# A change to a kernel

A Trainium2 kernel in raw Bass. Each change is traced through the code before it is run; then its result is given, and at the end why.

## The inputs

The reference program's inputs, by name, type and shape:

~~~text
x: float32 [32, 64, 1024]
cond_128: float32 [32, 128]
L0_cond_W0: float32 [128, 128]
L0_cond_b0: float32 [128]
L0_cond_W1: float32 [128, 128]
L0_cond_b1: float32 [128]
L0_cond_W2: float32 [128, 8]
L0_cond_b2: float32 [8]
L0_cond_weight: float32 [8, 64, 64, 1]
L0_cond_bias_k: float32 [8, 64]
L0_ffn_W_base: float32 [1024, 1024]
L0_ffn_gate_W: float32 [8, 1024]
L0_ffn_A: float32 [8, 8, 1024]
L0_ffn_B: float32 [8, 1024, 8]
~~~

## The kernel

This version passes the check below.

~~~python
import concourse.bass as bass
from concourse import mybir
from contextlib import ExitStack
F32 = mybir.dt.float32
F32R = mybir.dt.float32r
U32 = mybir.dt.uint32
I32 = mybir.dt.int32
ACT = mybir.ActivationFunctionType
ALU = mybir.AluOpType
AX = mybir.AxisListType
P = 128
BATCH, CH, D = 32, 64, 1024
TOK = BATCH * CH
TILES = TOK // P
PAIRS = TILES // 2
KC = D // P
K = 8
E, R = 8, 8
ER = E * R
SCALING = 2.0
HID = 128
GZ = E + ER
OG = P // K // 2
NG = CH // OG
REP = P // K
AGG_BANK = 2
G = 3
WIDTH = [364, 366, 366]
FIRST = [0, 364, 730]
NCOL = GZ + D
assert sum(WIDTH) == NCOL
SKIP = [GZ, 0, 0]
OUT0 = [0, WIDTH[0] - GZ, WIDTH[0] - GZ + WIDTH[1]]
OUTN = [WIDTH[0] - GZ, WIDTH[1], WIDTH[2]]
C_EMB, C_W0, C_W1, C_W2 = 0, 32, 160, 288
C_B0, C_B1, C_B2 = 296, 297, 298
C_MLP = 306
C_BK = 306
C_WL = C_BK + P
C_ALL = C_WL + NG * P
PC = 2
PIECES = G * KC // PC
PER_G = KC // PC
def build(nc, x, xt, wext, bt, small, out):
    x_t = x.rearrange("b c h -> (b c) h").rearrange("(t p) h -> t p h", p=P)
    out_t = out.rearrange("b c h -> (b c) h").rearrange("(t p) h -> t p h", p=P)
    with ExitStack() as ctx:
        def sb(name, shape, dt=F32):
            return ctx.enter_context(nc.sbuf_tensor(name, shape, dt))
        def ps(name):
            return ctx.enter_context(nc.psum_tensor(name, [P, 512], F32))
        def sem(name):
            return ctx.enter_context(nc.semaphore(name))
        w_raw = sb("w_raw", [P, KC * NCOL])
        w_hi = sb("w_hi", [P, KC * NCOL], F32R)
        w_lo = sb("w_lo", [P, KC * NCOL], F32R)
        fold = sb("fold", [P, PC * max(WIDTH)])
        w_part = sb("w_part", [P, NCOL])
        part_hi = sb("part_hi", [P, NCOL], F32R)
        part_lo = sb("part_lo", [P, NCOL], F32R)
        w_sum = sb("w_sum", [P, NCOL])
        b_hi = sb("b_hi", [P, D], F32R)
        b_lo = sb("b_lo", [P, D], F32R)
        xt_raw = sb("xt_raw", [P, 2, D])
        xt_hi = sb("xt_hi", [P, 2, D], F32R)
        xt_lo = sb("xt_lo", [P, 2, D], F32R)
        x_nat = sb("x_nat", [P, 2, D])
        z_hi = sb("z_hi", [P, NCOL], F32R)
        z_lo = sb("z_lo", [P, NCOL], F32R)
        out_sb = sb("out_sb", [P, 2, D])
        agg = sb("agg", [P, TILES, CH])
        blk_hi = sb("blk_hi", [P, 2, P], F32R)
        blk_lo = sb("blk_lo", [P, 2, P], F32R)
        bias = sb("bias", [P, TILES])
        par = sb("par", [P, C_ALL])
        act_g = sb("act_g", [P, 2, BATCH])
        ones = sb("ones", [1, BATCH])
        ones_r = sb("ones_r", [P, P], F32R)
        att_max = sb("att_max", [BATCH, 1])
        att_exp = sb("att_exp", [BATCH, K])
        att_sum = sb("att_sum", [BATCH, 1])
        att_inv = sb("att_inv", [BATCH, 1])
        att_rep = sb("att_rep", [BATCH, REP, K])
        att_t = sb("att_t", [P, BATCH])
        att_diag = sb("att_diag", [P, OG, TILES])
        ident32 = sb("ident32", [BATCH, BATCH])
        group_mask = sb("group_mask", [P, REP])
        ident = sb("ident", [P, P])
        ident_r = sb("ident_r", [P, P], F32R)
        expert_i = sb("expert_i", [P, E], I32)
        expert_no = sb("expert_no", [P, E])
        logits = sb("logits", [P, E])
        z_a = sb("z_a", [P, ER])
        top = sb("top", [P, 8])
        top_at = sb("top_at", [P, 8], U32)
        onehot = sb("onehot", [P, 2, E])
        ratio = sb("ratio", [P, 1])
        denom = sb("denom", [P, 1])
        weight = sb("weight", [P, 2])
        gate_a = sb("gate_a", [P, E])
        gate = sb("gate", [P, E])
        lora = sb("lora", [P, ER])
        lora_split = sb("lora_split", [P, 2, ER], F32R)
        lora_t = sb("lora_t", [P, P], F32R)
        z_ps = [ps(f"z_ps{g}") for g in range(G)]
        o_ps = [ps(f"o_ps{g}") for g in range(G)]
        t_ps = ps("t_ps")
        s_ps = ps("s_ps")
        mlp_loaded = sem("mlp_loaded")
        par_loaded = sem("par_loaded")
        bt_loaded = sem("bt_loaded")
        x0_loaded = [sem("x0_loaded_first"), sem("x0_loaded_second")]
        xt_loaded = [sem("xt_loaded_even"), sem("xt_loaded_odd")]
        xn_loaded = [sem("xn_loaded_even"), sem("xn_loaded_odd")]
        w_loaded = [sem(f"w_loaded{n}") for n in range(PIECES)]
        out_stored = [sem("out_stored_even"), sem("out_stored_odd")]
        consts = sem("consts")
        ones_ready = sem("ones_ready")
        zeros_ready = sem("zeros_ready")
        expert_ready = sem("expert_ready")
        ident_ready = sem("ident_ready")
        mlp_mm = sem("mlp_mm")
        mlp_g = sem("mlp_g")
        att_step = sem("att_step")
        att_exped = sem("att_exped")
        att_mm = sem("att_mm")
        diag_ready = sem("diag_ready")
        bias_mm = sem("bias_mm")
        bias_ready = sem("bias_ready")
        agg_mm = sem("agg_mm")
        agg_ready = sem("agg_ready")
        w0_hi_ready = sem("w0_hi_ready")
        w_hi_ready = sem("w_hi_ready")
        w_lo_ready = sem("w_lo_ready")
        fold_step = sem("fold_step")
        part_hi_ready = sem("part_hi_ready")
        part_lo_ready = sem("part_lo_ready")
        sum_mm = sem("sum_mm")
        sum_ready = sem("sum_ready")
        b_hi_ready = sem("b_hi_ready")
        b_lo_ready = sem("b_lo_ready")
        x_hi_ready = sem("x_hi_ready")
        x_lo_ready = sem("x_lo_ready")
        x0_hi_ready = sem("x0_hi_ready")
        x01_lo_ready = sem("x01_lo_ready")
        x_biased = sem("x_biased")
        z_done = sem("z_done")
        z_hi_ready = sem("z_hi_ready")
        z_lo_ready = sem("z_lo_ready")
        blk_hi_ready = sem("blk_hi_ready")
        blk_lo_ready = sem("blk_lo_ready")
        o_done = sem("o_done")
        gate_step = sem("gate_step")
        ratio_ready = sem("ratio_ready")
        lora_t_mm = sem("lora_t_mm")
        lora_t_ready = sem("lora_t_ready")
        main_done = sem("main_done")
        evacuated = sem("evacuated")
        GATE_STEPS = 13
        def w_cols(w, g, k):
            at = KC * FIRST[g] + k * WIDTH[g]
            return w[:, at:at + WIDTH[g]]
        def piece(w, n):
            g, q = n // PER_G, n % PER_G
            at = KC * FIRST[g] + q * PC * WIDTH[g]
            return w[:, at:at + PC * WIDTH[g]]
        def x_half(half):
            return slice(half * D // 2, (half + 1) * D // 2)
        def z_cols(z, g):
            return z[:, FIRST[g]:FIRST[g] + WIDTH[g]]
        block = ctx.enter_context(nc.Block())
        @block.sync
        def _(sp):
            def load_xt(t, parity):
                sp.dma_start(xt_raw[:, parity, :], xt[t]).then_inc(xt_loaded[parity], 16)
            def load_xn(t, parity):
                sp.dma_start(x_nat[:, parity, :], x_t[t]).then_inc(xn_loaded[parity], 16)
            sp.dma_start(par[:, 0:C_MLP], small[:, 0:C_MLP]).then_inc(mlp_loaded, 16)
            for n in range(PIECES):
                if n < 2:
                    cols = x_half(n)
                    sp.dma_start(xt_raw[:, 0, cols], xt[0][:, cols]).then_inc(x0_loaded[n], 16)
                sp.dma_start(piece(w_raw, n), piece(wext, n)).then_inc(w_loaded[n], 16)
                if n == PER_G - 1:
                    sp.dma_start(par[:, C_MLP:C_ALL], small[:, C_MLP:C_ALL]).then_inc(par_loaded, 16)
            load_xt(1, 1)
            for half in range(2):
                sp.dma_start(out_sb[half * ER:(half + 1) * ER, 0, :], bt).then_inc(bt_loaded, 16)
            load_xn(0, 0)
            load_xn(1, 1)
            for t in range(2):
                sp.wait_ge(x01_lo_ready, 2 * (t + 1))
                load_xt(t + 2, t)
            def step(j, parity, load_t=True, load=True):
                t = 2 * j + parity
                if load_t:
                    sp.wait_ge(x_lo_ready, t - 2)
                    load_xt(t + 1, 1 - parity)
                sp.wait_ge(evacuated, G * t)
                sp.dma_start(out_t[t - 1], out_sb[:, 1 - parity, :]).then_inc(out_stored[1 - parity], 16)
                if load:
                    load_xn(t + 1, 1 - parity)
            step(0, 1, load_t=False)
            step(1, 0, load_t=False)
            step(1, 1)
            with sp.Fori(2, PAIRS - 1) as j:
                step(j, 0)
                step(j, 1)
            step(PAIRS - 1, 0)
            step(PAIRS - 1, 1, load_t=False, load=False)
            for g in range(G):
                sp.wait_ge(evacuated, G * (TILES - 1) + g + 1)
                cols = slice(OUT0[g], OUT0[g] + OUTN[g])
                sp.dma_start(out_t[TILES - 1][:, cols], out_sb[:, 1, cols]).then_inc(out_stored[1], 16)
            sp.wait_ge(out_stored[0], PAIRS * 16)
            sp.wait_ge(out_stored[1], (PAIRS - 1 + G) * 16)
        @block.gpsimd
        def _(pool):
            nc.gpsimd.memset(ones[:, :], 1.0).then_inc(consts, 1)
            nc.gpsimd.memset(ones_r[:, :].bitcast(F32), 1.0).then_inc(ones_ready, 1)
            nc.gpsimd.memset(ident32[:, :], 0.0).then_inc(consts, 1)
            nc.gpsimd.memset(group_mask[:, :], 1.0).then_inc(consts, 1)
            nc.gpsimd.memset(ident[:, :], 0.0).then_inc(consts, 1)
            nc.gpsimd.memset(blk_hi[:, :, :].bitcast(U32), 0).then_inc(zeros_ready, 1)
            nc.gpsimd.memset(blk_lo[:, :, :].bitcast(U32), 0).then_inc(zeros_ready, 1)
            pool.wait_ge(consts, 4)
            nc.gpsimd.affine_select(out=ident32[:, :], in_=ident32[:, :], compare_op=ALU.not_equal, fill=1.0,
                                    base=0, pattern=[[-1, BATCH]], channel_multiplier=1).then_inc(consts, 1)
            nc.gpsimd.affine_select(out=group_mask[:, :], in_=group_mask[:, :], compare_op=ALU.is_ge, fill=0.0,
                                    base=0, pattern=[[-K, REP]], channel_multiplier=1).then_inc(consts, 1)
            pool.wait_ge(consts, 6)
            nc.gpsimd.affine_select(out=group_mask[:, :], in_=group_mask[:, :], compare_op=ALU.is_ge, fill=0.0,
                                    base=K - 1, pattern=[[K, REP]], channel_multiplier=-1).then_inc(consts, 1)
            nc.gpsimd.affine_select(out=ident[:, :], in_=ident[:, :], compare_op=ALU.not_equal, fill=1.0,
                                    base=0, pattern=[[-1, P]], channel_multiplier=1).then_inc(consts, 1)
            nc.gpsimd.iota(expert_i[:, :], pattern=[[1, E]], base=0, channel_multiplier=0).then_inc(consts, 1)
            pool.wait_ge(consts, 9)
            nc.gpsimd.tensor_copy(expert_no[:, :], expert_i[:, :]).then_inc(expert_ready, 1)
            def x_low(t, parity):
                pool.wait_ge(x_hi_ready, t)
                nc.gpsimd.tensor_tensor(xt_lo[:, parity, :], xt_raw[:, parity, :],
                                        xt_hi[:, parity, :].bitcast(F32), ALU.subtract).then_inc(x_lo_ready, 1)
            def fold_group(g):
                width = PC * WIDTH[g]
                n0 = PER_G * g
                pool.wait_ge(w_loaded[n0], 16)
                for q in range(1, PER_G):
                    pool.wait_ge(w_loaded[n0 + q], 16)
                    if q > 1:
                        pool.wait_ge(fold_step, n0 + q - 1)
                    nc.gpsimd.tensor_tensor(fold[:, 0:width], piece(w_raw, n0) if q == 1 else fold[:, 0:width],
                                            piece(w_raw, n0 + q), ALU.add).then_inc(fold_step, 1)
                pool.wait_ge(fold_step, n0 + PER_G - 1)
                nc.gpsimd.tensor_tensor(z_cols(w_part, g), fold[:, 0:WIDTH[g]], fold[:, WIDTH[g]:width],
                                        ALU.add).then_inc(fold_step, 1)
                pool.wait_ge(part_hi_ready, g + 1)
                nc.gpsimd.tensor_tensor(z_cols(part_lo, g), z_cols(w_part, g), z_cols(part_hi, g).bitcast(F32),
                                        ALU.subtract).then_inc(part_lo_ready, 1)
            for g in range(G):
                fold_group(g)
            with pool.Fori(1, PAIRS) as j:
                x_low(2 * j, 0)
                x_low(2 * j + 1, 1)
        @block.scalar
        def _(act):
            def x_high(j, parity, first=False):
                t = 2 * j + parity
                act.wait_ge(xt_loaded[parity], (j + parity) * 16)
                if not first:
                    act.wait_ge(z_done, G * (t - 1))
                nc.scalar.activation(xt_hi[:, parity, :], xt_raw[:, parity, :], ACT.Copy).then_inc(x_hi_ready, 1)
            def w_high(n):
                act.wait_ge(w_loaded[n], 16)
                nc.scalar.activation(piece(w_hi, n), piece(w_raw, n), ACT.Copy).then_inc(w_hi_ready, 1)
            def z_high(t, g, first=False):
                act.wait_ge(z_done, G * t + g + 1)
                if not first:
                    act.wait_ge(o_done, G * (t - 1) + g + 1)
                nc.scalar.activation(z_cols(z_hi, g), z_ps[g][:, 0:WIDTH[g]], ACT.Copy).then_inc(z_hi_ready, 1)
            def block_high(t, parity, first=False):
                if not first:
                    act.wait_ge(o_done, G * (t - 1))
                for s in range(2):
                    rows = slice(CH * s, CH * (s + 1))
                    nc.scalar.activation(blk_hi[rows, parity, rows],
                                         agg[rows, bass.ds(t, 1), :].rearrange("p t c -> p (t c)"),
                                         ACT.Copy).then_inc(blk_hi_ready, 1)
            def part_high(g):
                act.wait_ge(fold_step, PER_G * (g + 1))
                nc.scalar.activation(z_cols(part_hi, g), z_cols(w_part, g), ACT.Copy).then_inc(part_hi_ready, 1)
            def sum_copy(g):
                act.wait_ge(sum_mm, g + 1)
                nc.scalar.activation(z_cols(w_sum, g), s_ps[:, 0:WIDTH[g]], ACT.Copy).then_inc(sum_ready, 1)
            def step(j, parity, last=False):
                t = 2 * j + parity
                z_high(t - 1, 2)
                act.wait_ge(lora_t_mm, t)
                nc.scalar.activation(lora_t[:, :], t_ps[:, 0:P], ACT.Copy).then_inc(lora_t_ready, 1)
                if not last:
                    x_high(j + parity, 1 - parity)
                z_high(t, 0)
                block_high(t, parity)
                if last:
                    ratio_exp(t)
                    z_high(t, 1)
                else:
                    z_high(t, 1)
                    ratio_exp(t)
            def ratio_exp(t):
                act.wait_ge(gate_step, GATE_STEPS * t + 3)
                nc.scalar.activation(ratio[:, 0:1], top[:, 0:1], ACT.Exp, bias=top[:, 1:2],
                                     scale=-1.0).then_inc(ratio_ready, 1)
            nc.scalar.preload_act_table(ACT.Gelu)
            act.wait_ge(mlp_loaded, 16)
            for layer, at in ((0, C_B0), (1, C_B1)):
                act.wait_ge(mlp_mm, layer + 1)
                nc.scalar.activation(act_g[:, layer, :], s_ps[:, BATCH * layer:BATCH * (layer + 1)], ACT.Gelu,
                                     bias=par[:, at:at + 1]).then_inc(mlp_g, 1)
            nc.scalar.preload_act_table(ACT.Exp)
            w_high(1)
            act.wait_ge(att_step, 1)
            nc.scalar.activation(att_exp[:, :], s_ps[0:BATCH, 64:64 + K], ACT.Exp, bias=att_max[:, 0:1],
                                 accum_out=att_sum[:, 0:1]).then_inc(att_exped, 1)
            w_high(2)
            w_high(3)
            w_high(4)
            w_high(5)
            z_high(0, 0, first=True)
            for g in range(NG // AGG_BANK):
                act.wait_ge(agg_mm, g + 1)
                n = AGG_BANK * OG
                src = (o_ps + [t_ps])[g][:, 0:n * TILES].rearrange("p (o t) -> p t o", o=n)
                nc.scalar.activation(agg[:, :, n * g:n * (g + 1)], src, ACT.Copy).then_inc(agg_ready, 1)
                if g < PER_G - 2:
                    w_high(PER_G + g + 2)
                if g == 2:
                    part_high(0)
            act.wait_ge(zeros_ready, 2)
            act.wait_ge(agg_ready, NG // AGG_BANK)
            block_high(0, 0, first=True)
            for n in range(2 * PER_G, PIECES):
                w_high(n)
                if n == 2 * PER_G + 2:
                    z_high(0, 1, first=True)
            sum_copy(0)
            x_high(0, 1, first=True)
            act.wait_ge(consts, 8)
            nc.scalar.activation(ident_r[:, :], ident[:, :], ACT.Copy).then_inc(ident_ready, 1)
            ratio_exp(0)
            part_high(1)
            act.wait_ge(bt_loaded, 32)
            nc.scalar.activation(b_hi[:, :], out_sb[:, 0, :], ACT.Copy).then_inc(b_hi_ready, 1)
            z_high(0, 2, first=True)
            act.wait_ge(lora_t_mm, 1)
            nc.scalar.activation(lora_t[:, :], t_ps[:, 0:P], ACT.Copy).then_inc(lora_t_ready, 1)
            sum_copy(1)
            x_high(1, 0)
            block_high(1, 1, first=True)
            z_high(1, 0)
            part_high(2)
            z_high(1, 1)
            ratio_exp(1)
            sum_copy(2)
            with act.Fori(1, PAIRS - 1) as j:
                step(j, 0)
                step(j, 1)
            step(PAIRS - 1, 0)
            step(PAIRS - 1, 1, last=True)
            act.wait_ge(lora_t_mm, TILES)
            nc.scalar.activation(lora_t[:, :], t_ps[:, 0:P], ACT.Copy).then_inc(lora_t_ready, 1)
            z_high(TILES - 1, 2)
        @block.vector
        def _(dve):
            def x_low(t, half):
                cols = x_half(half)
                nc.vector.tensor_tensor(xt_lo[:, t, cols], xt_raw[:, t, cols],
                                        xt_hi[:, t, cols].bitcast(F32), ALU.subtract).then_inc(x01_lo_ready, 1)
            def w_low(n):
                dve.wait_ge(w0_hi_ready if n == 0 else w_hi_ready, max(n, 1))
                nc.vector.tensor_tensor(piece(w_lo, n), piece(w_raw, n), piece(w_hi, n).bitcast(F32),
                                        ALU.subtract).then_inc(w_lo_ready, 1)
            def z_low(t, g):
                dve.wait_ge(z_hi_ready, G * t + g + 1)
                nc.vector.tensor_tensor(z_cols(z_lo, g), z_ps[g][:, 0:WIDTH[g]], z_cols(z_hi, g).bitcast(F32),
                                        ALU.subtract).then_inc(z_lo_ready, 1)
            def block_low(t, parity):
                dve.wait_ge(blk_hi_ready, 2 * t + 2)
                for s in range(2):
                    rows = slice(CH * s, CH * (s + 1))
                    nc.vector.tensor_tensor(blk_lo[rows, parity, rows],
                                            agg[rows, bass.ds(t, 1), :].rearrange("p t c -> p (t c)"),
                                            blk_hi[rows, parity, rows].bitcast(F32),
                                            ALU.subtract).then_inc(blk_lo_ready, 1)
            def x_bias(j, parity, cols=slice(0, D)):
                t = 2 * j + parity
                dve.wait_ge(xn_loaded[parity], (j + 1) * 16)
                nc.vector.scalar_tensor_tensor(x_nat[:, parity, cols], w_sum[:, GZ + cols.start:GZ + cols.stop],
                                               bias[:, bass.ds(t, 1)], x_nat[:, parity, cols],
                                               ALU.mult, ALU.add).then_inc(x_biased, 1)
            def gating(t):
                base = GATE_STEPS * t
                dve.wait_ge(o_done, G * t + 1)
                nc.vector.scalar_tensor_tensor(logits[:, :], w_sum[:, 0:E], bias[:, bass.ds(t, 1)],
                                               o_ps[0][:, 0:E], ALU.mult, ALU.add).then_inc(gate_step, 1)
                dve.wait_ge(gate_step, base + 1)
                nc.vector.scalar_tensor_tensor(z_a[:, :], w_sum[:, E:GZ], bias[:, bass.ds(t, 1)],
                                               o_ps[0][:, E:GZ], ALU.mult, ALU.add).then_inc(gate_step, 1)
                nc.vector.max(top[:, :], logits[:, :]).then_inc(gate_step, 1)
                dve.wait_ge(ratio_ready, t + 1)
                nc.vector.tensor_scalar(denom[:, :], ratio[:, :], 1.0, 1.0 / SCALING,
                                        ALU.add, ALU.mult).then_inc(gate_step, 1)
                nc.vector.max_index(top_at[:, :], top[:, :], logits[:, :]).then_inc(gate_step, 1)
                dve.wait_ge(gate_step, base + 4)
                nc.vector.reciprocal(weight[:, 0:1], denom[:, :]).then_inc(gate_step, 1)
                dve.wait_ge(gate_step, base + 5)
                nc.vector.tensor_tensor(onehot[:, :, :], expert_no[:, None, :].to_broadcast([P, 2, E]),
                                        top_at[:, 0:2, None].to_broadcast([P, 2, E]),
                                        ALU.is_equal).then_inc(gate_step, 1)
                dve.wait_ge(gate_step, base + 6)
                nc.vector.tensor_tensor(weight[:, 1:2], weight[:, 0:1], ratio[:, :],
                                        ALU.mult).then_inc(gate_step, 1)
                dve.wait_ge(gate_step, base + 7)
                nc.vector.tensor_scalar(gate_a[:, :], onehot[:, 0, :], weight[:, 0:1], None,
                                        ALU.mult).then_inc(gate_step, 1)
                dve.wait_ge(gate_step, base + 9)
                nc.vector.scalar_tensor_tensor(gate[:, :], onehot[:, 1, :], weight[:, 1:2], gate_a[:, :],
                                               ALU.mult, ALU.add).then_inc(gate_step, 1)
                dve.wait_ge(gate_step, base + 10)
                nc.vector.tensor_tensor(lora[:, :].rearrange("p (e r) -> p e r", r=R),
                                        z_a[:, :].rearrange("p (e r) -> p e r", r=R),
                                        gate[:, :, None].to_broadcast([P, E, R]),
                                        ALU.mult).then_inc(gate_step, 1)
                dve.wait_ge(gate_step, base + 11)
                nc.vector.tensor_copy(lora_split[:, 0, :], lora[:, :]).then_inc(gate_step, 1)
                dve.wait_ge(gate_step, base + 12)
                nc.vector.tensor_tensor(lora_split[:, 1, :], lora[:, :], lora_split[:, 0, :].bitcast(F32),
                                        ALU.subtract).then_inc(gate_step, 1)
            def add_out(j, parity, first=False, groups=range(G)):
                t = 2 * j + parity
                dve.wait_ge(x_biased, t + G)
                if not first:
                    dve.wait_ge(out_stored[parity], j * 16)
                for g in groups:
                    cols = slice(OUT0[g], OUT0[g] + OUTN[g])
                    dve.wait_ge(main_done, G * t + g + 1)
                    nc.vector.tensor_tensor(out_sb[:, parity, cols], o_ps[g][:, SKIP[g]:SKIP[g] + OUTN[g]],
                                            x_nat[:, parity, cols], ALU.add).then_inc(evacuated, 1)
            def step(j, parity, early=False, last=False):
                t = 2 * j + parity
                z_low(t - 1, 2)
                x_bias(j, parity)
                z_low(t, 0)
                block_low(t, parity)
                add_out(j - 1 + parity, 1 - parity, first=early)
                if last:
                    gating(t)
                    z_low(t, 1)
                else:
                    z_low(t, 1)
                    gating(t)
            def x0_high(half):
                cols = x_half(half)
                dve.wait_ge(x0_loaded[half], 16)
                nc.vector.tensor_copy(xt_hi[:, 0, cols], xt_raw[:, 0, cols]).then_inc(x0_hi_ready, 1)
                dve.wait_ge(x0_hi_ready, half + 1)
            x0_high(0)
            x_low(0, 0)
            dve.wait_ge(w_loaded[0], 16)
            nc.vector.tensor_copy(piece(w_hi, 0), piece(w_raw, 0)).then_inc(w0_hi_ready, 1)
            w_low(0)
            dve.wait_ge(mlp_mm, 3)
            nc.vector.tensor_reduce(att_max[:, 0:1], s_ps[0:BATCH, 64:64 + K], AX.X, ALU.max,
                                    negate=True).then_inc(att_step, 1)
            x0_high(1)
            x_low(0, 1)
            w_low(1)
            dve.wait_ge(att_exped, 1)
            nc.vector.reciprocal(att_inv[:, :], att_sum[:, :]).then_inc(att_step, 1)
            dve.wait_ge(att_step, 2)
            nc.vector.tensor_scalar(att_rep[:, :, :], att_exp[:, None, :].to_broadcast([BATCH, REP, K]),
                                    att_inv[:, 0:1], None, ALU.mult).then_inc(att_step, 1)
            w_low(2)
            w_low(3)
            dve.wait_ge(att_mm, 1)
            nc.vector.tensor_copy(att_t[:, :], s_ps[:, 96:96 + BATCH]).then_inc(att_step, 1)
            dve.wait_ge(att_step, 4)
            dve.wait_ge(consts, 7)
            for s in range(2):
                rows = slice(CH * s, CH * (s + 1))
                att_s = att_t[rows, :].rearrange("p (t s) -> p t s", s=2)[:, :, s]
                nc.vector.tensor_tensor(att_diag[rows, :, :],
                                        group_mask[rows, OG * s:OG * (s + 1), None].to_broadcast([CH, OG, TILES]),
                                        att_s[:, None, :].to_broadcast([CH, OG, TILES]),
                                        ALU.mult).then_inc(diag_ready, 1)
            w_low(PER_G)
            dve.wait_ge(bias_mm, 1)
            for s in range(2):
                rows = slice(CH * s, CH * (s + 1))
                src = s_ps[rows, 128:128 + BATCH].rearrange("p (t s) -> p t s", s=2)[:, :, s]
                nc.vector.tensor_copy(bias[rows, :], src).then_inc(bias_ready, 1)
            z_low(0, 0)
            for n in range(PER_G + 1, 2 * PER_G):
                w_low(n)
            block_low(0, 0)
            for n in range(2 * PER_G, PIECES):
                w_low(n)
                if n == 2 * PER_G + 2:
                    z_low(0, 1)
            dve.wait_ge(x_hi_ready, 1)
            x_low(1, 0)
            x_low(1, 1)
            dve.wait_ge(expert_ready, 1)
            dve.wait_ge(bias_ready, 2)
            dve.wait_ge(sum_ready, 1)
            gating(0)
            dve.wait_ge(b_hi_ready, 1)
            nc.vector.tensor_tensor(b_lo[:, :], out_sb[:, 0, :], b_hi[:, :].bitcast(F32),
                                    ALU.subtract).then_inc(b_lo_ready, 1)
            def first_tile_out(g):
                cols = slice(OUT0[g], OUT0[g] + OUTN[g])
                dve.wait_ge(sum_ready, g + 1)
                x_bias(0, 0, cols)
                dve.wait_ge(x_biased, g + 1)
                dve.wait_ge(main_done, g + 1)
                nc.vector.tensor_tensor(out_sb[:, 0, cols], o_ps[g][:, SKIP[g]:SKIP[g] + OUTN[g]],
                                        x_nat[:, 0, cols], ALU.add).then_inc(evacuated, 1)
            z_low(0, 2)
            block_low(1, 1)
            z_low(1, 0)
            first_tile_out(0)
            first_tile_out(1)
            z_low(1, 1)
            gating(1)
            first_tile_out(2)
            x_bias(0, 1)
            step(1, 0, early=True)
            step(1, 1)
            with dve.Fori(2, PAIRS - 1) as j:
                step(j, 0)
                step(j, 1)
            step(PAIRS - 1, 0)
            step(PAIRS - 1, 1, last=True)
            add_out(PAIRS - 1, 1, groups=range(1))
            z_low(TILES - 1, G - 1)
            add_out(PAIRS - 1, 1, groups=range(1, G - 1))
            cols = slice(OUT0[G - 1], D)
            dve.wait_ge(o_done, G * TILES)
            nc.vector.tensor_tensor(out_sb[:, 1, cols], o_ps[G - 1][:, 0:WIDTH[G - 1]], x_nat[:, 1, cols],
                                    ALU.add).then_inc(evacuated, 1)
        @block.tensor
        def _(pe):
            def z_group(t, parity, g, chunks=range(KC), by_piece=False, bank_free=False):
                if not bank_free:
                    pe.wait_ge(z_lo_ready, G * (t - 1) + g + 1)
                for k in chunks:
                    if by_piece and k % PC == 0:
                        pe.wait_ge(w_lo_ready, PER_G * g + k // PC + 1)
                    hi = xt_hi[:, parity, k * P:(k + 1) * P]
                    lo = xt_lo[:, parity, k * P:(k + 1) * P]
                    dst = z_ps[g][:, 0:WIDTH[g]]
                    nc.tensor.matmul(dst, hi, w_cols(w_hi, g, k), start=(k == 0), stop=False)
                    nc.tensor.matmul(dst, hi, w_cols(w_lo, g, k), start=False, stop=False)
                    last = nc.tensor.matmul(dst, lo, w_cols(w_hi, g, k), start=False, stop=(k == KC - 1))
                if k == KC - 1:
                    last.then_inc(z_done, 1)
            def o_group(t, parity, g, bank_free=False, start=True):
                pe.wait_ge(z_hi_ready, G * t + g + 1)
                if g == 0:
                    pe.wait_ge(blk_lo_ready, 2 * (t + 1))
                if not bank_free:
                    pe.wait_ge(evacuated, G * (t - 1) + g + 1)
                dst = o_ps[g][:, 0:WIDTH[g]]
                nc.tensor.matmul(dst, blk_hi[:, parity, :], z_cols(z_hi, g), start=start, stop=False,
                                 skip_group_check=True)
                nc.tensor.matmul(dst, blk_lo[:, parity, :], z_cols(z_hi, g), start=False, stop=False,
                                 skip_group_check=True)
                pe.wait_ge(z_lo_ready, G * t + g + 1)
                nc.tensor.matmul(dst, blk_hi[:, parity, :], z_cols(z_lo, g), start=False, stop=not start,
                                 skip_group_check=True).then_inc(o_done, 1)
            def lora_groups(t, groups=range(G)):
                pe.wait_ge(lora_t_ready, t + 1)
                for g in groups:
                    cols = slice(OUT0[g], OUT0[g] + OUTN[g])
                    dst = o_ps[g][:, SKIP[g]:SKIP[g] + OUTN[g]]
                    nc.tensor.matmul(dst, lora_t[:, :], b_hi[:, cols], start=False, stop=False,
                                     skip_group_check=True)
                    nc.tensor.matmul(dst, lora_t[:, :], b_lo[:, cols], start=False, stop=True,
                                     skip_group_check=True).then_inc(main_done, 1)
            def transpose_lora(t):
                pe.wait_ge(gate_step, GATE_STEPS * (t + 1))
                nc.tensor.matmul(t_ps[:, 0:P], lora_split[:, :, :].rearrange("p a c -> p (a c)"), ident_r[:, :],
                                 start=True, stop=True).then_inc(lora_t_mm, 1)
            def step(j, parity):
                t = 2 * j + parity
                pe.wait_ge(x_lo_ready, t - 1)
                z_group(t, parity, 0)
                o_group(t - 1, 1 - parity, 2)
                lora_groups(t - 1)
                z_group(t, parity, 1)
                o_group(t, parity, 0)
                z_group(t, parity, 2)
                o_group(t, parity, 1)
                transpose_lora(t)
            def row_sums(g):
                if g > 0:
                    pe.wait_ge(sum_ready, g)
                pe.wait_ge(part_lo_ready, g + 1)
                nc.tensor.matmul(s_ps[:, 0:WIDTH[g]], ones_r[:, :], z_cols(part_hi, g), start=True, stop=False)
                nc.tensor.matmul(s_ps[:, 0:WIDTH[g]], ones_r[:, :], z_cols(part_lo, g),
                                 start=False, stop=True).then_inc(sum_mm, 1)
            def warm(n):
                for _ in range(n):
                    nc.tensor.matmul(t_ps[:, :], ones_r[:, :], ones_r[:, None, :].to_broadcast([P, 4, P]),
                                     start=True, stop=True)
            pe.wait_ge(ones_ready, 1)
            warm(5)
            pe.wait_ge(mlp_loaded, 16)
            nc.tensor.matmul(s_ps[:, 0:BATCH], par[:, C_W0:C_W0 + HID], par[:, C_EMB:C_EMB + BATCH],
                             start=True, stop=True).then_inc(mlp_mm, 1)
            warm(1)
            pe.wait_ge(mlp_g, 1)
            nc.tensor.matmul(s_ps[:, BATCH:2 * BATCH], par[:, C_W1:C_W1 + HID], act_g[:, 0, :],
                             start=True, stop=True).then_inc(mlp_mm, 1)
            warm(2)
            pe.wait_ge(mlp_g, 2)
            pe.wait_ge(consts, 1)
            nc.tensor.matmul(s_ps[0:BATCH, 64:64 + K], act_g[:, 1, :], par[:, C_W2:C_W2 + K],
                             start=True, stop=False)
            nc.tensor.matmul(s_ps[0:BATCH, 64:64 + K], ones[:, :], par[0:1, C_B2:C_B2 + K],
                             start=False, stop=True).then_inc(mlp_mm, 1)
            warm(1)
            pe.wait_ge(x01_lo_ready, 1)
            z_group(0, 0, 0, chunks=range(PC + 1), by_piece=True, bank_free=True)
            pe.wait_ge(att_step, 3)
            pe.wait_ge(consts, 5)
            nc.tensor.matmul(s_ps[:, 96:96 + BATCH], att_rep[:, :, :].rearrange("b o k -> b (o k)"),
                             ident32[:, :], start=True, stop=True).then_inc(att_mm, 1)
            z_group(0, 0, 0, chunks=range(PC + 1, KC // 2), by_piece=True, bank_free=True)
            pe.wait_ge(x01_lo_ready, 2)
            z_group(0, 0, 0, chunks=range(KC // 2, KC), by_piece=True, bank_free=True)
            pe.wait_ge(att_step, 4)
            pe.wait_ge(par_loaded, 16)
            nc.tensor.matmul(s_ps[:, 128:128 + BATCH], par[0:K, C_BK:C_BK + P], att_t[0:K, :],
                             start=True, stop=True).then_inc(bias_mm, 1)
            pe.wait_ge(diag_ready, 2)
            for g in range(NG):
                bank = (o_ps + [t_ps])[g // AGG_BANK]
                at = g % AGG_BANK * OG * TILES
                mm = nc.tensor.matmul(bank[:, at:at + OG * TILES], par[:, C_WL + P * g:C_WL + P * (g + 1)],
                                      att_diag[:, :, :].rearrange("p o t -> p (o t)"), start=True, stop=True)
                if g % AGG_BANK == AGG_BANK - 1:
                    mm.then_inc(agg_mm, 1)
            z_group(0, 0, 1, by_piece=True, bank_free=True)
            pe.wait_ge(bias_ready, 2)
            row_sums(0)
            pe.wait_ge(agg_ready, NG // AGG_BANK)
            o_group(0, 0, 0, bank_free=True)
            z_group(0, 0, 2, by_piece=True, bank_free=True)
            o_group(0, 0, 1, bank_free=True)
            pe.wait_ge(x01_lo_ready, 4)
            z_group(1, 1, 0, chunks=range(KC - 2))
            pe.wait_ge(ident_ready, 1)
            transpose_lora(0)
            row_sums(1)
            z_group(1, 1, 0, chunks=range(KC - 2, KC), bank_free=True)
            o_group(0, 0, 2, bank_free=True)
            pe.wait_ge(b_lo_ready, 1)
            lora_groups(0)
            z_group(1, 1, 1)
            o_group(1, 1, 0)
            z_group(1, 1, 2, chunks=range(KC // 2))
            row_sums(2)
            z_group(1, 1, 2, chunks=range(KC // 2, KC), bank_free=True)
            o_group(1, 1, 1)
            transpose_lora(1)
            with pe.Fori(1, PAIRS - 1) as j:
                step(j, 0)
                step(j, 1)
            step(PAIRS - 1, 0)
            t = TILES - 1
            pe.wait_ge(x_lo_ready, t - 1)
            z_group(t, 1, 0)
            o_group(t - 1, 0, 2)
            lora_groups(t - 1)
            z_group(t, 1, 1, chunks=range(KC // 2))
            o_group(t, 1, 0)
            z_group(t, 1, 1, chunks=range(KC // 2, KC), bank_free=True)
            z_group(t, 1, 2, chunks=range(KC // 2))
            o_group(t, 1, 1)
            transpose_lora(t)
            z_group(t, 1, 2, chunks=range(KC // 2, KC), bank_free=True)
            lora_groups(t, groups=range(G - 1))
            pe.wait_ge(evacuated, G * t)
            dst = o_ps[G - 1][:, 0:WIDTH[G - 1]]
            nc.tensor.matmul(dst, lora_t[:, :], b_hi[:, OUT0[G - 1]:D], start=True, stop=False,
                             skip_group_check=True)
            nc.tensor.matmul(dst, lora_t[:, :], b_lo[:, OUT0[G - 1]:D], start=False, stop=False,
                             skip_group_check=True)
            o_group(t, 1, G - 1, start=False)
def kernel(**inputs):
    import numpy as np
    import concourse.bacc as bacc
    from concourse import mybir as mb
    from concourse.bass_utils import run_bass_kernel_spmd
    a = {k: np.asarray(v) for k, v in inputs.items()}
    wt = np.concatenate([a["L0_ffn_gate_W"], a["L0_ffn_A"].reshape(ER, D), a["L0_ffn_W_base"]], axis=0).T
    wt = wt.reshape(KC, P, NCOL).transpose(1, 0, 2)
    wext = np.concatenate([wt[:, :, f:f + n].reshape(P, KC * n) for f, n in zip(FIRST, WIDTH)], axis=1)
    bt = a["L0_ffn_B"].transpose(0, 2, 1).reshape(ER, D)
    small = np.zeros((P, C_ALL), np.float32)
    small[:, C_EMB:C_EMB + BATCH] = a["cond_128"].T
    small[:, C_W0:C_W0 + HID] = a["L0_cond_W0"]
    small[:, C_W1:C_W1 + HID] = a["L0_cond_W1"]
    small[:, C_W2:C_W2 + K] = a["L0_cond_W2"]
    small[:, C_B0] = a["L0_cond_b0"]
    small[:, C_B1] = a["L0_cond_b1"]
    small[0, C_B2:C_B2 + K] = a["L0_cond_b2"]
    for s in range(2):
        small[0:K, C_BK + CH * s:C_BK + CH * (s + 1)] = a["L0_cond_bias_k"]
    wl = a["L0_cond_weight"].reshape(K, NG, OG, CH).transpose(2, 0, 1, 3).reshape(CH, NG, CH)
    for s in range(2):
        view = small[CH * s:CH * (s + 1), C_WL:C_ALL]
        for g in range(NG):
            view[:, P * g + CH * s:P * g + CH * (s + 1)] = wl[:, g]
    xt = a["x"].reshape(TILES, P, KC, P).transpose(0, 3, 2, 1).reshape(TILES, P, D)
    nc = bacc.Bacc("TRN2", target_bir_lowering=False, num_devices=1)
    arrays = {"x_in": a["x"], "xt_in": xt, "wext_in": wext, "bt_in": bt, "small_in": small}
    arrays = {k: np.ascontiguousarray(v) for k, v in arrays.items()}
    aps = [nc.dram_tensor(k, v.shape, mb.dt.from_np(v.dtype), kind="ExternalInput").ap() for k, v in arrays.items()]
    out = nc.dram_tensor("out_0", (BATCH, CH, D), mb.dt.float32, kind="ExternalOutput").ap()
    build(nc, *aps, out)
    r = run_bass_kernel_spmd(nc, [arrays], core_ids=[0])
    return r.results[0]["out_0"]
~~~

## The check

Each version is built for the chip and then run in the instruction-level simulator with its race detector on. The run must end, and the outputs must be finite and agree with the reference within bounds. A version can fail by a data race, a semaphore race, a deadlock, NaN or inf, wrong values, a read of memory that it has not written, or a refusal by the build. The simulator fills memory that was never written with NaN and refuses most reads of bytes that still belong to an earlier tile. The race detector takes semaphore waits and drains, with what follows from them, as order. Queue order serves between TensorE's matmuls and transposes, except in the row-tile case below; on another engine it does not order a compute instruction's write after an earlier compute instruction's read, whatever the distance. It also counts as data races, when nothing orders them, two engines on one PSUM bank and 32-partition quadrant, reads included; two matmuls from different row tiles of one tiling mode into one bank and quadrant; and two Pool instructions in which different Q7 cores both read or both write the same 16 partitions, the cores being counted from each operand's start partition. A wait on an engine's compute instruction covers its earlier compute instructions. Most reads of SBUF or PSUM bytes last written under another tensor's name are refused, padding included.

## Change 1, to the kernel above

~~~diff
--- before.py
+++ after.py
@@ -24,6 +24,7 @@
 NG = CH // OG
 REP = P // K
 AGG_BANK = 2
+GS = 160
 G = 3
 WIDTH = [364, 366, 366]
 FIRST = [0, 364, 730]
@@ -55,6 +56,7 @@
         w_hi = sb("w_hi", [P, KC * NCOL], F32R)
         w_lo = sb("w_lo", [P, KC * NCOL], F32R)
         fold = sb("fold", [P, PC * max(WIDTH)])
+        g_part = sb("g_part", [P, GZ])
         w_part = sb("w_part", [P, NCOL])
         part_hi = sb("part_hi", [P, NCOL], F32R)
         part_lo = sb("part_lo", [P, NCOL], F32R)
@@ -76,6 +78,7 @@
         act_g = sb("act_g", [P, 2, BATCH])
         ones = sb("ones", [1, BATCH])
         ones_r = sb("ones_r", [P, P], F32R)
+        ones_32 = sb("ones_32", [P, P])
         att_max = sb("att_max", [BATCH, 1])
         att_exp = sb("att_exp", [BATCH, K])
         att_sum = sb("att_sum", [BATCH, 1])
@@ -116,6 +119,7 @@
         out_stored = [sem("out_stored_even"), sem("out_stored_odd")]
         consts = sem("consts")
         ones_ready = sem("ones_ready")
+        ones32_ready = sem("ones32_ready")
         zeros_ready = sem("zeros_ready")
         expert_ready = sem("expert_ready")
         ident_ready = sem("ident_ready")
@@ -132,6 +136,10 @@
         w0_hi_ready = sem("w0_hi_ready")
         w_hi_ready = sem("w_hi_ready")
         w_lo_ready = sem("w_lo_ready")
+        g_part_ready = sem("g_part_ready")
+        g_sum_mm = sem("g_sum_mm")
+        g_sum_ready = sem("g_sum_ready")
+        late_biased = sem("late_biased")
         fold_step = sem("fold_step")
         part_hi_ready = sem("part_hi_ready")
         part_lo_ready = sem("part_lo_ready")
@@ -191,17 +199,21 @@
             for t in range(2):
                 sp.wait_ge(x01_lo_ready, 2 * (t + 1))
                 load_xt(t + 2, t)
-            def step(j, parity, load_t=True, load=True):
+            def step(j, parity, load_t=True, load=True, keep=False):
                 t = 2 * j + parity
                 if load_t:
                     sp.wait_ge(x_lo_ready, t - 2)
                     load_xt(t + 1, 1 - parity)
                 sp.wait_ge(evacuated, G * t)
-                sp.dma_start(out_t[t - 1], out_sb[:, 1 - parity, :]).then_inc(out_stored[1 - parity], 16)
+                if not keep:
+                    sp.dma_start(out_t[t - 1], out_sb[:, 1 - parity, :]).then_inc(out_stored[1 - parity], 16)
                 if load:
                     load_xn(t + 1, 1 - parity)
-            step(0, 1, load_t=False)
-            step(1, 0, load_t=False)
+            step(0, 1, load_t=False, keep=True)
+            step(1, 0, load_t=False, keep=True)
+            for t in range(2):
+                sp.wait_ge(late_biased, t + 1)
+                sp.dma_start(out_t[t], out_sb[:, t, :]).then_inc(out_stored[t], 16)
             step(1, 1)
             with sp.Fori(2, PAIRS - 1) as j:
                 step(j, 0)
@@ -221,6 +233,7 @@
             nc.gpsimd.memset(ident32[:, :], 0.0).then_inc(consts, 1)
             nc.gpsimd.memset(group_mask[:, :], 1.0).then_inc(consts, 1)
             nc.gpsimd.memset(ident[:, :], 0.0).then_inc(consts, 1)
+            nc.gpsimd.memset(ones_32[:, :], 1.0).then_inc(ones32_ready, 1)
             nc.gpsimd.memset(blk_hi[:, :, :].bitcast(U32), 0).then_inc(zeros_ready, 1)
             nc.gpsimd.memset(blk_lo[:, :, :].bitcast(U32), 0).then_inc(zeros_ready, 1)
             pool.wait_ge(consts, 4)
@@ -256,6 +269,7 @@
                 pool.wait_ge(part_hi_ready, g + 1)
                 nc.gpsimd.tensor_tensor(z_cols(part_lo, g), z_cols(w_part, g), z_cols(part_hi, g).bitcast(F32),
                                         ALU.subtract).then_inc(part_lo_ready, 1)
+            pool.wait_ge(w_lo_ready, PIECES)
             for g in range(G):
                 fold_group(g)
             with pool.Fori(1, PAIRS) as j:
@@ -290,16 +304,21 @@
                 nc.scalar.activation(z_cols(part_hi, g), z_cols(w_part, g), ACT.Copy).then_inc(part_hi_ready, 1)
             def sum_copy(g):
                 act.wait_ge(sum_mm, g + 1)
-                nc.scalar.activation(z_cols(w_sum, g), s_ps[:, 0:WIDTH[g]], ACT.Copy).then_inc(sum_ready, 1)
-            def step(j, parity, last=False):
+                nc.scalar.activation(w_sum[:, FIRST[g] + SKIP[g]:FIRST[g] + WIDTH[g]], s_ps[:, SKIP[g]:WIDTH[g]],
+                                     ACT.Copy).then_inc(sum_ready, 1)
+            def step(j, parity, last=False, sums=False):
                 t = 2 * j + parity
                 z_high(t - 1, 2)
                 act.wait_ge(lora_t_mm, t)
                 nc.scalar.activation(lora_t[:, :], t_ps[:, 0:P], ACT.Copy).then_inc(lora_t_ready, 1)
+                if sums:
+                    sum_copy(1)
                 if not last:
                     x_high(j + parity, 1 - parity)
                 z_high(t, 0)
                 block_high(t, parity)
+                if sums:
+                    part_high(2)
                 if last:
                     ratio_exp(t)
                     z_high(t, 1)
@@ -333,8 +352,6 @@
                 nc.scalar.activation(agg[:, :, n * g:n * (g + 1)], src, ACT.Copy).then_inc(agg_ready, 1)
                 if g < PER_G - 2:
                     w_high(PER_G + g + 2)
-                if g == 2:
-                    part_high(0)
             act.wait_ge(zeros_ready, 2)
             act.wait_ge(agg_ready, NG // AGG_BANK)
             block_high(0, 0, first=True)
@@ -342,26 +359,29 @@
                 w_high(n)
                 if n == 2 * PER_G + 2:
                     z_high(0, 1, first=True)
-            sum_copy(0)
+            act.wait_ge(g_sum_mm, 1)
+            nc.scalar.activation(w_sum[:, 0:GZ], s_ps[:, GS:GS + GZ], ACT.Copy).then_inc(g_sum_ready, 1)
             x_high(0, 1, first=True)
             act.wait_ge(consts, 8)
             nc.scalar.activation(ident_r[:, :], ident[:, :], ACT.Copy).then_inc(ident_ready, 1)
             ratio_exp(0)
-            part_high(1)
             act.wait_ge(bt_loaded, 32)
             nc.scalar.activation(b_hi[:, :], out_sb[:, 0, :], ACT.Copy).then_inc(b_hi_ready, 1)
             z_high(0, 2, first=True)
             act.wait_ge(lora_t_mm, 1)
             nc.scalar.activation(lora_t[:, :], t_ps[:, 0:P], ACT.Copy).then_inc(lora_t_ready, 1)
-            sum_copy(1)
             x_high(1, 0)
             block_high(1, 1, first=True)
             z_high(1, 0)
-            part_high(2)
+            part_high(0)
             z_high(1, 1)
+            sum_copy(0)
             ratio_exp(1)
+            part_high(1)
+            step(1, 0, sums=True)
             sum_copy(2)
-            with act.Fori(1, PAIRS - 1) as j:
+            step(1, 1)
+            with act.Fori(2, PAIRS - 1) as j:
                 step(j, 0)
                 step(j, 1)
             step(PAIRS - 1, 0)
@@ -435,9 +455,12 @@
                 dve.wait_ge(gate_step, base + 12)
                 nc.vector.tensor_tensor(lora_split[:, 1, :], lora[:, :], lora_split[:, 0, :].bitcast(F32),
                                         ALU.subtract).then_inc(gate_step, 1)
-            def add_out(j, parity, first=False, groups=range(G)):
+            def add_out(j, parity, first=False, groups=range(G), early=False):
                 t = 2 * j + parity
-                dve.wait_ge(x_biased, t + G)
+                if early:
+                    dve.wait_ge(xn_loaded[parity], 16)
+                else:
+                    dve.wait_ge(x_biased, t - 1)
                 if not first:
                     dve.wait_ge(out_stored[parity], j * 16)
                 for g in groups:
@@ -445,14 +468,26 @@
                     dve.wait_ge(main_done, G * t + g + 1)
                     nc.vector.tensor_tensor(out_sb[:, parity, cols], o_ps[g][:, SKIP[g]:SKIP[g] + OUTN[g]],
                                             x_nat[:, parity, cols], ALU.add).then_inc(evacuated, 1)
+            def late_bias(t):
+                nc.vector.scalar_tensor_tensor(out_sb[:, t, :], w_sum[:, GZ:NCOL], bias[:, t:t + 1], out_sb[:, t, :],
+                                               ALU.mult, ALU.add).then_inc(late_biased, 1)
             def step(j, parity, early=False, last=False):
                 t = 2 * j + parity
                 z_low(t - 1, 2)
-                x_bias(j, parity)
+                if not early:
+                    x_bias(j, parity)
                 z_low(t, 0)
                 block_low(t, parity)
-                add_out(j - 1 + parity, 1 - parity, first=early)
-                if last:
+                add_out(j - 1 + parity, 1 - parity, first=early, early=early)
+                if early:
+                    z_low(t, 1)
+                    gating(t)
+                    dve.wait_ge(sum_ready, G)
+                    late_bias(0)
+                    dve.wait_ge(evacuated, 2 * G)
+                    late_bias(1)
+                    x_bias(j, parity)
+                elif last:
                     gating(t)
                     z_low(t, 1)
                 else:
@@ -492,6 +527,9 @@
                                         group_mask[rows, OG * s:OG * (s + 1), None].to_broadcast([CH, OG, TILES]),
                                         att_s[:, None, :].to_broadcast([CH, OG, TILES]),
                                         ALU.mult).then_inc(diag_ready, 1)
+            nc.vector.tensor_reduce(g_part[:, :],
+                                    w_raw[:, 0:KC * WIDTH[0]].rearrange("p (k c) -> p c k", k=KC)[:, 0:GZ, :],
+                                    AX.X, ALU.add).then_inc(g_part_ready, 1)
             w_low(PER_G)
             dve.wait_ge(bias_mm, 1)
             for s in range(2):
@@ -511,28 +549,25 @@
             x_low(1, 1)
             dve.wait_ge(expert_ready, 1)
             dve.wait_ge(bias_ready, 2)
-            dve.wait_ge(sum_ready, 1)
+            dve.wait_ge(g_sum_ready, 1)
             gating(0)
             dve.wait_ge(b_hi_ready, 1)
             nc.vector.tensor_tensor(b_lo[:, :], out_sb[:, 0, :], b_hi[:, :].bitcast(F32),
                                     ALU.subtract).then_inc(b_lo_ready, 1)
             def first_tile_out(g):
                 cols = slice(OUT0[g], OUT0[g] + OUTN[g])
-                dve.wait_ge(sum_ready, g + 1)
-                x_bias(0, 0, cols)
-                dve.wait_ge(x_biased, g + 1)
                 dve.wait_ge(main_done, g + 1)
                 nc.vector.tensor_tensor(out_sb[:, 0, cols], o_ps[g][:, SKIP[g]:SKIP[g] + OUTN[g]],
                                         x_nat[:, 0, cols], ALU.add).then_inc(evacuated, 1)
             z_low(0, 2)
             block_low(1, 1)
             z_low(1, 0)
+            dve.wait_ge(xn_loaded[0], 16)
             first_tile_out(0)
             first_tile_out(1)
             z_low(1, 1)
             gating(1)
             first_tile_out(2)
-            x_bias(0, 1)
             step(1, 0, early=True)
             step(1, 1)
             with dve.Fori(2, PAIRS - 1) as j:
@@ -590,7 +625,14 @@
                 pe.wait_ge(gate_step, GATE_STEPS * (t + 1))
                 nc.tensor.matmul(t_ps[:, 0:P], lora_split[:, :, :].rearrange("p a c -> p (a c)"), ident_r[:, :],
                                  start=True, stop=True).then_inc(lora_t_mm, 1)
-            def step(j, parity):
+            def row_sums(g):
+                if g > 0:
+                    pe.wait_ge(sum_ready, g)
+                pe.wait_ge(part_lo_ready, g + 1)
+                nc.tensor.matmul(s_ps[:, 0:WIDTH[g]], ones_r[:, :], z_cols(part_hi, g), start=True, stop=False)
+                nc.tensor.matmul(s_ps[:, 0:WIDTH[g]], ones_r[:, :], z_cols(part_lo, g),
+                                 start=False, stop=True).then_inc(sum_mm, 1)
+            def step(j, parity, sums=False):
                 t = 2 * j + parity
                 pe.wait_ge(x_lo_ready, t - 1)
                 z_group(t, parity, 0)
@@ -599,15 +641,10 @@
                 z_group(t, parity, 1)
                 o_group(t, parity, 0)
                 z_group(t, parity, 2)
+                if sums:
+                    row_sums(2)
                 o_group(t, parity, 1)
                 transpose_lora(t)
-            def row_sums(g):
-                if g > 0:
-                    pe.wait_ge(sum_ready, g)
-                pe.wait_ge(part_lo_ready, g + 1)
-                nc.tensor.matmul(s_ps[:, 0:WIDTH[g]], ones_r[:, :], z_cols(part_hi, g), start=True, stop=False)
-                nc.tensor.matmul(s_ps[:, 0:WIDTH[g]], ones_r[:, :], z_cols(part_lo, g),
-                                 start=False, stop=True).then_inc(sum_mm, 1)
             def warm(n):
                 for _ in range(n):
                     nc.tensor.matmul(t_ps[:, :], ones_r[:, :], ones_r[:, None, :].to_broadcast([P, 4, P]),
@@ -650,9 +687,10 @@
                                       att_diag[:, :, :].rearrange("p o t -> p (o t)"), start=True, stop=True)
                 if g % AGG_BANK == AGG_BANK - 1:
                     mm.then_inc(agg_mm, 1)
+            pe.wait_ge(ones32_ready, 1)
+            pe.wait_ge(g_part_ready, 1)
+            nc.tensor.matmul(s_ps[:, GS:GS + GZ], ones_32[:, :], g_part[:, :], start=True, stop=True).then_inc(g_sum_mm, 1)
             z_group(0, 0, 1, by_piece=True, bank_free=True)
-            pe.wait_ge(bias_ready, 2)
-            row_sums(0)
             pe.wait_ge(agg_ready, NG // AGG_BANK)
             o_group(0, 0, 0, bank_free=True)
             z_group(0, 0, 2, by_piece=True, bank_free=True)
@@ -661,7 +699,6 @@
             z_group(1, 1, 0, chunks=range(KC - 2))
             pe.wait_ge(ident_ready, 1)
             transpose_lora(0)
-            row_sums(1)
             z_group(1, 1, 0, chunks=range(KC - 2, KC), bank_free=True)
             o_group(0, 0, 2, bank_free=True)
             pe.wait_ge(b_lo_ready, 1)
@@ -669,11 +706,16 @@
             z_group(1, 1, 1)
             o_group(1, 1, 0)
             z_group(1, 1, 2, chunks=range(KC // 2))
-            row_sums(2)
+            pe.wait_ge(bias_ready, 2)
+            pe.wait_ge(g_sum_ready, 1)
+            row_sums(0)
             z_group(1, 1, 2, chunks=range(KC // 2, KC), bank_free=True)
             o_group(1, 1, 1)
             transpose_lora(1)
-            with pe.Fori(1, PAIRS - 1) as j:
+            row_sums(1)
+            step(1, 0, sums=True)
+            step(1, 1)
+            with pe.Fori(2, PAIRS - 1) as j:
                 step(j, 0)
                 step(j, 1)
             step(PAIRS - 1, 0)
~~~

### Trace

1. Hunks in order.
- Constant GS=160.
- SBUF `g_part` [128,72] F32 and `ones_32` [128,128] F32.
- Semaphores ones32_ready, g_part_ready, g_sum_mm, g_sum_ready, late_biased.
- SP: `step` gains `keep`. Stores of tiles 0 and 1 now follow `late_biased`.
- Pool: memset of `ones_32`; wait on `w_lo_ready` 12 before `fold_group(0)`.
- Act: `sum_copy` skips GZ columns for g=0. part_high(0..2) and sum_copy(0..2) move later, some into step(1,0). A copy of s_ps[160:232] to w_sum[0:72] is added; Fori starts at 2.
- DVE: `add_out` waits differ. `late_bias` is added, step(1,0) is reordered, a `tensor_reduce` fills `g_part`, and gating(0) waits on `g_sum_ready`. `first_tile_out` loses x_bias, and x_bias(0,1) goes.
- PE: `row_sums` moves. A float32 matmul goes into s_ps[160:232]; the `bias_ready` wait moves from before z_group(0,0,2) to before row_sums(0). Fori starts at 2.

2. SBUF growth is 72*4 + 128*4 = 800 bytes per partition. The growth is small; no sum is made here.

3. Does the Pool memset of `ones_32` disturb the count on `consts`? It increments `ones32_ready`, so the waits for 4, 6 and 9 see the same increments. PE waits `ones32_ready` 1 before reading. Closed.

4. Is `w_raw` of group 0 loaded when the `tensor_reduce` reads it? The view covers KC*364 columns, which is pieces 0 to 3. DVE waited `w_loaded[0]` itself. w_low(1), w_low(2) and w_low(3) waited `w_hi_ready` 1, 2 and 3, each incremented by Act after `act.wait_ge(w_loaded[n], 16)`. All four pieces are covered. The result is 72 values per partition, shape [P, 72], and the input is [P, 72, 8] reduced on X. Legal and written before PE reads it, by `g_part_ready`.

5. The new matmul: `nc.tensor.matmul(s_ps[:, GS:GS + GZ], ones_32[:, :], g_part[:, :], ...)`. It writes s_ps, one tensor of 512 fp32, hence one bank, on all four quadrants. Columns 160:232 do not overlap the bias columns 128:160. Its start clears only status bits of finished groups, since bias_mm's single matmul is complete. Values are not harmed by that.

6. Who else touches the s_ps bank around then? DVE runs, in order: diag_ready products, `tensor_reduce(...).then_inc(g_part_ready, 1)`, `w_low(PER_G)`, `dve.wait_ge(bias_mm, 1)`, then two copies `nc.vector.tensor_copy(bias[rows, :], src)` whose src is `s_ps[rows, 128:128 + BATCH]`. The copies come after the instruction that increments `g_part_ready`.

7. Does any PE wait order the new matmul after those copies? PE's order is: bias_mm matmul, `pe.wait_ge(diag_ready, 2)`, the aggregation matmuls without waits, `ones32_ready` 1, `g_part_ready` 1, the new matmul. diag_ready and g_part_ready come from DVE instructions ahead of the copies, and a wait covers only earlier ones. The old `pe.wait_ge(bias_ready, 2)`, which stood ahead of the first s_ps write, now stands before row_sums(0), far later.

8. Does any DVE wait order the copies before or after the matmul in the other direction? The copies wait on `bias_mm` 1, from an earlier PE matmul; `g_sum_mm` is waited on only by Act. So a PE write and two DVE reads of s_ps, same bank, quadrants 0-1 and 2-3, have no order either way. The Trainium skill's PSUM page says that guarding must be by bank and quadrant, not by address, and that a TensorE write against a VectorE read there raises PSUM_COLLISION. The check counts this as a data race. It does not depend on timing: no chain of semaphores exists on any schedule.

9. The Act read `s_ps[:, GS:GS + GZ]` waits `g_sum_mm` 1, and row_sums(0) waits `g_sum_ready` 1 and `bias_ready` 2. Those uses are ordered.

10. Pool, Act and PE around the moved sums. Pool runs fold_group(0..2), each with `pool.wait_ge(part_hi_ready, g + 1)`, then the x_low loop that alone increments `x_lo_ready`. The added `w_lo_ready` 12 is met by the twelve DVE w_low calls, none of which needs the folds. Folds 0 and 1: part_high(0) follows z_high(1,0), and part_high(1) follows ratio_exp(1); PE's row_sums(0) waits `part_lo_ready` 1, after z_group(1,1,1). Both close.

11. Fold 2: part_high(2) is now inside Act step(1,0,sums=True), after `z_high(t, 0)` with t=2. That z_high waits `z_done` G*2+0+1 = 7. The seventh increment is PE's z_group(2,0,0), which follows `pe.wait_ge(x_lo_ready, t - 1)` = 1. `x_lo_ready` 1 comes from Pool's x_low(2), which stands after fold_group(2), which waits `part_hi_ready` 3, which is part_high(2). Act waits for PE, PE for Pool, Pool for Act. In the old code part_high(2) stood after z_high(1,0), outside this cycle. This is a certain hang, at tile 2.

12. The remaining waits, briefly. DVE's first tiles write `out_sb` without the bias; `late_bias(0)` then waits `sum_ready` 3, and `late_bias(1)` waits `evacuated` 6. `add_out` with t=2 in step(1,1) waits `x_biased` 1, met by the single x_bias(1,0) that now ends step(1,0), and t-1 counts the later tiles likewise. SP waits `late_biased` 1 and 2 before storing tiles 0 and 1; its out_stored counts still total PAIRS*16 for even. These lie past the hang of step 11.

13. Weighing. Two faults are certain: the unordered s_ps accesses of steps 6 to 8, and the cycle of step 11. The bank race is met during tile 0, just after the aggregation matmuls; the cycle stops the run only at tile 2, after PE, DVE and Act have executed the racing instructions. No build-time refusal shows in the operands. The forecast is a data race on the s_ps bank between the gate-sum matmul and DVE's bias copies, with the deadlock as the alternative should the race be reported only after the run ends.

Verdict before the run: it fails with a data race (chance of passing: 2 in 100).

### Result

The version failed with a data race.

~~~text
PsumBankConflict: PSUM bank conflict (core 0): DVE READ(s_ps) and the earlier PE WRITE(s_ps) both use PSUM bank 7, partitions 0-31, and nothing orders them: the earlier instruction is PE instruction #48 and engine DVE is only synchronized with PE instructions through #39.
Prior Instruction I-1123 :  PE Matmult wait:S[g_part_ready]>=1 out=[dt.float32@s_ps_set+160:[[512, 128], [1, 72]]] in=[dt.float32@g_part_set:[[72, 128], [1, 72]], dt.float32@ones_32_set:[[128, 128], [1, 128]]] start_tensor_calc=True stop_tensor_calc=True tile_size=(128, 128) tile_position=(0, 0)  update:S[g_sum_mm]++1
Current Instruction I-553 : DVE TensorCopy wait:S[bias_mm]>=1 out=[dt.float32@bias_set:[[16, 64], [1, 16]]] in=[dt.float32@s_ps_set+128:[[512, 64], [2, 16]]]  update:S[bias_ready]++1
~~~

## Trying a fix

Steps 6 to 8 found it: PE #48 is the gate-sum matmul writing `s_ps+160`; DVE's unordered read is the first bias copy at `s_ps+128`, bank 7. `bias_ready` 2 must precede that matmul. Step 11's cycle is mended too, by moving `part_high(2)` before `z_high(2, 0)`.

~~~diff
--- before.py
+++ after.py
@@ -316,8 +316,8 @@
                 if not last:
                     x_high(j + parity, 1 - parity)
+                if sums:
+                    part_high(2)
                 z_high(t, 0)
                 block_high(t, parity)
-                if sums:
-                    part_high(2)
                 if last:
                     ratio_exp(t)
@@ -688,4 +688,5 @@
                 if g % AGG_BANK == AGG_BANK - 1:
                     mm.then_inc(agg_mm, 1)
+            pe.wait_ge(bias_ready, 2)
             pe.wait_ge(ones32_ready, 1)
             pe.wait_ge(g_part_ready, 1)
~~~

PE now starts the gate-sum matmul after both bias copies, which need only `bias_mm` and earlier work. `part_high(2)` needs `fold_step` 12, which Pool reaches after `part_high(1)`, so `x_low(2)` can run before Act waits for `z_done` 7. No count or space changes. The remaining risk is a later fault that the run never reached, in the delayed bias of tiles 0 and 1; the recount finds those waits ordered. Chance of passing: 88 in 100.

The patched version passed the check.

The pass shows that no unordered `s_ps` access is left and that the run ends; neither hunk was tried alone, and the patched version was not run on a chip. It cures both faults and keeps the change's parts. Given up: the first two chunks of `z_group(0, 0, 1)` now queue behind the bias copies; its later chunks already waited for `w_low(5)`, which DVE issues after those copies. The `bias_ready` wait before `row_sums(0)` is now redundant.

## Why change 1 failed

The check and the PSUM page set the rule by bank and quadrant, so disjoint columns do not separate a PE write from a DVE read. Before the change, `pe.wait_ge(bias_ready, 2)` stood before `row_sums(0)`, the next `s_ps` write after the bias copies.

A chip would be harmed where the two overlap: the PSUM page reports PSUM_COLLISION and mostly wrong data for colliding readers.

The trace in hindsight. Steps 6 to 8 decided it.

Step 7 is false in "stood ahead of the first s_ps write": the MLP, attention and bias matmuls write `s_ps` earlier. That wait stood ahead of the first `s_ps` write after the bias copies. The finding is unaffected. Step 13 is false in naming Act among the engines that execute the racing instructions: they are PE's matmul and DVE's copies.

The result settles the bank race. The cycle of steps 10 and 11 was never reached by a run of the failing version; by the code it holds there.

To carry over. When an access to a shared PSUM bank is added or moved, check that waits or drains order it, one way or the other, with every other engine's accesses to the same bank and 32-partition quadrant, reads and writes alike, even at other columns; a wait on an instruction that stands ahead of such an access does not cover that access.
